# A change to a kernel

A Trainium2 kernel in raw Bass. Each change is traced through the code before it is run; then its result is given, and at the end why.

## The inputs

From the reference program:

~~~python
kernel_name = 'mk_gnn_preln_d1_gnn_r8_4cb004'
~~~

The reference program's inputs, by name, type and shape:

~~~text
x: float32 [6250, 96]
src: int32 [100000]
dst: int32 [100000]
edge_attr_4: float32 [100000, 4]
L0_gnn_W_node: float32 [96, 96]
L0_gnn_b_node: float32 [96]
L0_gnn_g_node: float32 [96]
L0_gnn_beta_node: float32 [96]
L0_gnn_W_edge: float32 [4, 96]
L0_gnn_b_edge: float32 [96]
L0_gnn_g_edge: float32 [96]
L0_gnn_beta_edge: float32 [96]
L0_gnn_W_msg: float32 [288, 96]
L0_gnn_b_msg: float32 [96]
L0_gnn_g_msg: float32 [96]
L0_gnn_beta_msg: float32 [96]
~~~

## The kernel

This version passes the check below. Parts that the changes do not touch are left out, as marked.

~~~python
import concourse.bass as bass
from concourse import mybir
from contextlib import ExitStack
N, E, C, EF = 6250, 100000, 96, 4
P = 128
TILE = P
TPG = 4
GROUP = TPG * TILE
NG = -(-E // GROUP)
NTILES = NG * TPG
LAST_EDGES = E - (NG - 1) * GROUP
LAST_TILES = -(-LAST_EDGES // TILE)
LAST_ROWS = LAST_EDGES - (LAST_TILES - 1) * TILE
EP = NG * GROUP
WIN = 96
NB = -(-(N + WIN) // P)
NP = NB * P
NQ = -(-NB // 4)
EPS = 1e-5
# ... lines 20 to 25 stand in the diff
RAW = 12
# ... lines 27 to 32 left out
GEN_WINS = -(-N // WIN)
M1 = C + 1
RAMP_AT = P
# ... lines 36 to 56 stand in the diff
        def sem(name):
            return ctx.enter_context(nc.semaphore(name))
        ring = sb("ring", [P, RING * TPG * C])
# ... lines 60 to 66 left out
        h_t, agg = big_a[:, :], big_a[0:M1, :]
        big_b = sb("big_b", [P, N])
        node_t, edge_f = big_b[0:C, :], big_b[:, 0:SPLIT_F]
# ... lines 70 to 115 stand in the diff
        consts_in = sem("consts_in")
        we_in = sem("we_in")
        dst_in = sem("dst_in")
        src_first = sem("src_first")
# ... lines 120 to 126 stand in the diff
        z_ready = sem("z_ready")
# ... lines 128 to 142 left out
        agg_zeroed = sem("agg_zeroed")
# ... lines 144 to 146 left out
        bad_ready = sem("bad_ready")
        bad_counted = sem("bad_counted")
        flag_ready = sem("flag_ready")
# ... lines 150 to 154 left out
        p1_x = [sem(f"p1_x{k}") for k in range(4)]
# ... lines 156 to 158 left out
        main_ready = sem("main_ready")
        gather_done = [sem(f"gather_done{k}") for k in range(4)]
        gathered = sem("gathered")
        x_main = [sem(f"x_main{k}") for k in range(2)]
# ... lines 163 to 179 stand in the diff
        gen_rows = sem("gen_rows")
# ... lines 181 to 183 left out
        gen_sum = sem("gen_sum")
# ... lines 185 to 196 stand in the diff
        out_made = sem("out_made")
# ... lines 198 to 202 left out
        def at(i, j):
            return i + j // BODY, j % BODY
        def num(i, j):
            return i * BODY + j
        def exists(i, j):
            return not isinstance(i, int) or 0 <= num(i, j) < NG
        def wait(eng, s, value):
            if not isinstance(value, int) or value > 0:
                eng.wait_ge(s, value)
        def tiles(i, j):
            return LAST_TILES if isinstance(i, int) and num(i, j) == NG - 1 else TPG
# ... lines 214 to 264 left out
        def _(sp):
# ... lines 266 to 268 left out
            sp.dma_start(src_idx[:, 0:RAW * TPG], src_cols[:, 0:RAW * TPG]).then_inc(src_first, 16)
            for c in range(NB // LN_CHUNK):
                b0 = c * LN_CHUNK
# ... lines 272 to 279 stand in the diff
                sp.dma_start(p_table[512 * q:512 * q + 128 * quad(q), :].rearrange("(b p) c -> p b c", p=P),
                             zn[:, 4 * q:4 * q + quad(q), :]).then_inc(p_stored, 16)
            for s, name in enumerate(("hi", "mid", "lo")):
                sp.wait_ge(split_step, 2 * s + 1)
                for k, (part, _) in enumerate(STACK):
# ... lines 285 to 296 stand in the diff
                        sp.dma_start(q_table[512 * q:512 * q + 128 * quad(q), :].rearrange("(b p) c -> p b c", p=P),
# ... lines 298 to 302 left out
            load_p1(P1_LOOPS, P1_TAIL)
# ... lines 304 to 320 stand in the diff
                def fast(i):
# ... lines 322 to 340 stand in the diff
                sp.wait_ge(out_ready, q + 1)
                sp.dma_start(out_t[:, 512 * q:512 * q + nodes(q)], node_t[:, 512 * q:512 * q + nodes(q)]).then_inc(
# ... lines 343 to 345 left out
        def _(pool):
# ... lines 347 to 350 left out
            def row_gather(tile, table, idx, done):
                nc.gpsimd.indirect_dma_start(
                    out=ring[:, tile * C:(tile + 1) * C], out_offset=None, in_=table,
                    in_offset=bass.IndirectOffsetOnAxis(ap=idx, axis=0)).then_inc(done, 16)
# ... lines 355 to 362 left out
            with pool.If(outside < 1):
                for g in range(RAW, NG + AHEAD):
# ... lines 365 to 372 left out
                    if h >= RAW:
                        pool.wait_ge(gather_done[h % 4], 64 * ((h - RAW) // 4) + 16 * tiles(0, h))
                        pool.sem_inc(gathered, 1)
            with pool.Else():
                pool.wait_ge(q_stored, 16 * NQ)
                pool.wait_ge(p_kept, NQ + RAW)
                with pool.Fori(0, NG) as g:
                    pool.wait_ge(gen_turn, g + 1)
                    pool.wait_ge(gen_dst, g * 32 + 32)
# ... lines 382 to 395 stand in the diff
            def keep_p(q):
                act.wait_ge(p_made, q + 1)
                nc.scalar.copy(rows_of(q).rearrange("p b c -> p (b c)"), pc[:, q % 2, 0:C * quad(q)]).then_inc(p_kept, 1)
            def split(s):
                act.wait_ge(split_step, 2 * s) if s else act.wait_ge(edge_in, 16)
                nc.scalar.copy(splits[:, s, :], edge_f).then_inc(split_step, 1)
# ... lines 402 to 408 left out
            def ln_root(c):
                _, b0, n = ln_blocks(c)
# ... lines 411 to 413 left out
            for c in range(N_LN):
                rows, b0, n = ln_blocks(c)
                act.wait_ge(z_scales, c + 1)
                for b in range(ln_by_act(c)):
                    last = nc.scalar.activation(rows[:, b, :], rows[:, b, :], ACT.Identity,
                                                bias=ln_shift[:, b0 + b:b0 + b + 1],
                                                scale=ln_rstd[:, b0 + b:b0 + b + 1])
                last.then_inc(z_by_act, 1)
# ... lines 422 to 429 left out
            split(1)
# ... lines 431 to 440 stand in the diff
            def p1_unit(i, k):
                u = i * 4 + k
                act.wait_ge(p1_lin, u + 1)
                wait(act, p1_stat, u - 1)
                nc.scalar.activation(r_sb[0:C, k % 2, :], (pa, pb)[k % 2][0:C, :, :].rearrange("c a b -> c (a b)"),
                                     ACT.Relu).then_inc(p1_relu, 1)
# ... lines 447 to 465 left out
            nc.scalar.sqrt(sc[:, 4:6], sc[:, 2:4]).then_inc(sqrt_done, 1)
            act.wait_ge(flag_ready, 1)
            outside = act.value_load(flag[0:1, 0:1], min_val=0, max_val=2 * P)
            act.wait_ge(main_ready, 1)
            with act.If(outside < 1):
                def keep_edges(i, j):
                    i, j = at(i, j)
                    if not exists(i, j):
                        return
# ... lines 475 to 496 stand in the diff
                def fast(i):
                    for j in range(BODY):
# ... lines 499 to 501 left out
            with act.Else():
                with act.Fori(0, NG) as g:
# ... lines 504 to 513 stand in the diff
        def _(pe):
            pe.wait_ge(consts_in, 16)
            def turn(q):
# ... lines 517 to 520 left out
                wait(pe, h_kept, q - 1 if q < NQ else q)
                for b in range(quad(q)):
                    last = nc.tensor.transpose(turned(q)[:, 128 * b:128 * b + 128], rows_of(q)[:, b, :], ident[:, :])
                last.then_inc(z_turned, 1)
            def table(q, w, made):
                for b in range(quad(q)):
                    last = nc.tensor.matmul(pc[:, q % 2, C * b:C * b + C], h_of(q)[:, 128 * b:128 * b + 128], w[:, :],
                                            start=True, stop=True)
                last.then_inc(made, 1)
            turn(0)
            pe.wait_ge(h_zeroed, 16)
            for q in range(NQ):
# ... lines 533 to 535 left out
                wait(pe, p_kept, q - 1)
# ... lines 537 to 543 stand in the diff
            def p1_unit(i, k):
                u = i * 4 + k
# ... lines 546 to 552 stand in the diff
                    turn(q)
# ... lines 554 to 558 left out
                for q in p1_quads(i, k):
                    wait(pe, q_kept, q - 1)
# ... lines 561 to 570 left out
            def keep_clock(n):
                for _ in range(n):
                    nc.tensor.matmul(pa[:, 1, :], ident_b[:, :], xs[:, 1, 0:GROUP], start=True, stop=True)
            pe.wait_ge(flag_ready, 1)
            outside = pe.value_load(flag[0:1, 0:1], min_val=0, max_val=2 * P)
            pe.wait_ge(main_ready, 1)
            with pe.If(outside < 1):
                def edges(i, j):
# ... lines 579 to 581 left out
                    g, n = num(i, j), tiles(i, j)
# ... lines 583 to 612 stand in the diff
                    pe.wait_ge(msg_relu, g + 1)
# ... lines 614 to 620 stand in the diff
                edges(0, 1)
                products(0, 0)
                def fast(i):
                    for j in range(BODY):
                        edges(i, j + 2)
                        products(i, j + 1)
                        if isinstance(i, int) and num(i, j) >= NG - 2:
# ... lines 628 to 663 stand in the diff
                                 start=True, stop=True).then_inc(out_made, 1)
        @block.vector
        def _(dve):
            steps = [0]
            def link(ins):
                steps[0] += 1
# ... lines 670 to 682 stand in the diff
                if c < N_LN:
# ... lines 684 to 686 left out
                for b in range(n):
                    last = V.bn_stats(ln_st[:, b0 + b, :], rows[:, b, :])
# ... lines 689 to 697 left out
            def ln_apply(c):
# ... lines 699 to 705 left out
                for b in range(ln_by_act(c), n):
                    last = V.tensor_scalar(rows[:, b, :], rows[:, b, :], ln_mean[:, b0 + b:b0 + b + 1],
# ... lines 708 to 720 left out
            V.tensor_copy(ident_b[:, :], ident[:, :])
            link(V.tensor_copy(we_split[:, 0, :], we5[:, :]))
            link(V.tensor_tensor(we5[:, :], we5[:, :], we_split[:, 0, :], ALU.subtract))
# ... lines 724 to 746 stand in the diff
                if c + 1 < N_LN + N_RAW_EARLY:
                    ln_stats(c + 1)
                ln_apply(c)
            def p1_body(i, units=4):
                for k in range(units):
                    u = i * 4 + k
                    dve.wait_ge(p1_relu, u + 1)
                    for half in range(2):
                        n = LAST_EDGES if isinstance(i, int) and 2 * u + half == NG - 1 else GROUP
                        last = V.bn_stats(edge_st[:, bass.ds(u * 2 + half, 1), :].rearrange("c a s -> c (a s)"),
# ... lines 757 to 764 left out
                V.bn_stats(node_st[:, bass.ds(i, 1), :].rearrange("c a s -> c (a s)"),
                           node_t[:, bass.ds(i * MLP_CHUNK, MLP_CHUNK)]).then_inc(node_stat, 1)
# ... lines 767 to 769 left out
            dve.wait_ge(p1_stat, NG // 2)
            link(V.bn_aggr(sc[:, 0:2], edge_st[:, :, :].rearrange("c g s -> c (g s)")))
            V.tensor_scalar(sc[:, 2:3], sc[:, 1:2], EPS, None, ALU.add)
            V.tensor_scalar(sc[:, 3:4], sc[:, 7:8], EPS, None, ALU.add).then_inc(sqrt_asked, 1)
            dve.wait_ge(sqrt_done, 1)
# ... lines 775 to 781 stand in the diff
                            ALU.subtract).then_inc(shift_ready, 1)
# ... lines 783 to 791 stand in the diff
                dve.wait_ge(res_in, i * 16 + 16)
                V.scalar_tensor_tensor(part, part, sc[:, 10:11], res[:, 0:n], ALU.mult,
                                       ALU.add).then_inc(node_added, 1)
            outside = dve.value_load(flag[0:1, 0:1], min_val=0, max_val=2 * P)
            with dve.If(outside < 1):
                def build_hot(i, j):
                    i, j = at(i, j)
# ... lines 799 to 812 stand in the diff
                        return
                    g, n = num(i, j), tiles(i, j) * C
                    dve.wait_ge(pre_summed, g + 1)
                    dve.wait_ge(gathered, g + 1)
                    V.tensor_tensor(pc[:, j % 2, 0:n], pc[:, j % 2, 0:n],
# ... lines 818 to 854 stand in the diff
                    V.tensor_tensor(pc[:, 0, 0:TPG * C], pc[:, 0, 0:TPG * C], ring[:, 0:TPG * C],
                                    ALU.add).then_inc(gen_step, 1)
# ... lines 857 to 870 stand in the diff
                    V.memset(flag[0:1, 0:1], 0).then_inc(gen_turn, 1)
# ... lines 872 to 879 stand in the diff
            dve.wait_ge(sqrt_done, 2)
            link(V.reciprocal(sc[:, 12:13], sc[:, 12:13]))
            link(V.tensor_tensor(sc[:, 8:9], sc[:, 12:13], vec[:, G_MSG:G_MSG + 1], ALU.mult))
            V.tensor_scalar(fold[:, 0:C], ident[0:C, 0:C], sc[:, 8:9], None, ALU.mult)
            link(V.tensor_tensor(sc[:, 9:10], sc[:, 0:1], sc[:, 8:9], ALU.mult))
            V.tensor_tensor(fold[:, C:M1], vec[:, BT_MSG:BT_MSG + 1], sc[:, 9:10],
                            ALU.subtract).then_inc(fold_ready, 1)
            dve.wait_ge(fold_turned, 1)
            V.tensor_copy(s_diag[:, :], pa[0:M1, 0, 0:C]).then_inc(diag_kept, 1)
            dve.wait_ge(node_added, LOOPS)
            for q in range(NQ):
                dve.wait_ge(out_made, q + 1)
                part = node_t[:, 512 * q:512 * q + nodes(q)]
                V.scalar_tensor_tensor(part, out_bank(q), sc[:, 14:15], part, ALU.add,
                                       ALU.add).then_inc(out_ready, 1)
def kernel(**inputs):
# ... lines 896 to 899 left out
    x, src, dst, ea = (_np.asarray(inputs[k]) for k in ("x", "src", "dst", "edge_attr_4"))
    w = {k[7:]: _np.asarray(v) for k, v in inputs.items() if k.startswith("L0_gnn_")}
    x_pad = _np.zeros((NP, C), x.dtype)
    x_pad[:N] = x
    src_pad = _np.full(IDX_W * TILE, N, src.dtype)
# ... lines 905 to 910 stand in the diff
    packed = _np.zeros((P, PACKED), _np.float32)
    packed[:, 0:P] = _np.eye(P)
    packed[:, RAMP_AT:RAMP_AT + WIN] = _np.arange(WIN)
    for k, part in enumerate((w["W_node"], w["W_msg"][:C], w["W_msg"][C:2 * C], w["W_msg"][2 * C:])):
        packed[:C, WN_AT + k * C:WN_AT + (k + 1) * C] = part
# ... lines 916 to 921 stand in the diff
    w_edge[1:, :C] = w["W_edge"]
    arrays = {
        "x_rows": x,
        "x_nodes": x_pad.reshape(NB, P, C).transpose(1, 0, 2),
# ... lines 926 to 932 stand in the diff
# ... lines 933 to 938 left out
    args.append(nc.dram_tensor("out_t", (C, N), _mybir.dt.float32, kind="ExternalOutput").ap())
# ... lines 940 to 942 left out
~~~

## The check

Each version is built for the chip and then run in the instruction-level simulator with its race detector on. The run must end, and the outputs must be finite and agree with the reference within bounds. A version can fail by a data race, a semaphore race, a deadlock, NaN or inf, wrong values, a read of memory that it has not written, or a refusal by the build. The simulator fills memory that was never written with NaN and refuses most reads of bytes that still belong to an earlier tile. The race detector takes semaphore waits and drains, with what follows from them, as order. Queue order serves between TensorE's matmuls and transposes, except in the row-tile case below; on another engine it does not order a compute instruction's write after an earlier compute instruction's read, whatever the distance. It also counts as data races, when nothing orders them, two engines on one PSUM bank and 32-partition quadrant, reads included; two matmuls from different row tiles of one tiling mode into one bank and quadrant; and two Pool instructions in which different Q7 cores both read or both write the same 16 partitions, the cores being counted from each operand's start partition. A wait on an engine's compute instruction covers its earlier compute instructions. Most reads of SBUF or PSUM bytes last written under another tensor's name are refused, padding included.

## Change 1, to the kernel above

~~~diff
--- before.py
+++ after.py
@@ -20,6 +20,11 @@
 STACK = (("hi", "hi"), ("hi", "mid"), ("hi", "lo"), ("mid", "hi"), ("mid", "mid"), ("lo", "hi"))
 EROWS = EF + 1
 KROWS = len(STACK) * EROWS
+TWIN = 30
+REL_T, REL_G = KROWS, KROWS + 3
+KX = KROWS + 6
+ROWS, ROW_F = EP // 1024, 1024
+ROW_LAST = E - (ROWS - 1) * ROW_F
 SPLIT_F = EROWS * EP // P
 BODY = 4
 LOOPS = NG // BODY
@@ -36,21 +41,23 @@
 WN_AT = RAMP_AT + WIN
 BM_AT = WN_AT + 4 * C
 VEC_AT = BM_AT + C
-PACKED = VEC_AT + 7
+HOT_AT = VEC_AT + 7
+PACKED = HOT_AT + TWIN + WIN
 P1_LOOPS = NG // 8
 P1_TAIL = NG % 8 // 2
 Q_LOOPS = 3
 RAW_LOOPS = 3
 P1_PEELED = Q_LOOPS + RAW_LOOPS
 MLP_CHUNK = N // (P1_LOOPS + 1)
-MW = C + 1 + C
-W_GATHER, W_SUMS, W_SCALES, W_DIAG = (8, 4), 5, 9, 2
-def graph_layer(nc, x_rows, x_nodes, x_t, src_cols, dst_cols, group_base, edge_rows, packed, w_edge, out_t):
+HW = WIN + C + 1
+W_GATHER, W_SCALES, W_DIAG = (8, 4), 9, 2
+def graph_layer(nc, x_rows, x_nodes, x_t, src_cols, dst_cols, dst_rows, row_bases, tile_bases, edge_rows, packed, w_edge,
+                out_t):
     fp32, bf16, i32 = mybir.dt.float32, mybir.dt.bfloat16, mybir.dt.int32
     ALU, ACT, AX = mybir.AluOpType, mybir.ActivationFunctionType, mybir.AxisListType.X
     p_table = nc.dram_tensor("p_table", (NP, C), fp32, kind="Internal").ap()
     q_table = nc.dram_tensor("q_table", (NP, C), fp32, kind="Internal").ap()
-    x_stack = nc.dram_tensor("x_stack", (KROWS, EP), bf16, kind="Internal").ap()
+    x_stack = nc.dram_tensor("x_stack", (KX, EP), bf16, kind="Internal").ap()
     with ExitStack() as ctx:
         def sb(name, shape, dt=fp32):
             return ctx.enter_context(nc.sbuf_tensor(name, shape, dt))
@@ -70,46 +77,48 @@
         res = sb("res", [C, NODE_CHUNK])
         xs = sb("xs", [P, 4, 2 * GROUP], bf16)
         src_idx = sb("src_idx", [P, NTILES], i32)
-        dst_rel = sb("dst_rel", [P, NG, TPG])
-        base_b = sb("base_b", [P, NG], i32)
-        hot = sb("hot", [P, 4, TPG, WIN])
-        dst_i = hot[:, :, :, :].bitcast(i32).rearrange("p a t w -> p (a t w)")
-        dst_i2 = hot[:, 2:4, :, :].bitcast(i32).rearrange("p a t w -> p (a t w)")
+        bases = sb("bases", [1, NG + NTILES], i32)
+        row_base = sb("row_base", [ROWS, 10], i32)
         r_sb = sb("r_sb", [P, 2, 2 * GROUP])
+        rel, rel_sq = r_sb[0:ROWS, 0, :], r_sb[0:ROWS, 1, :]
+        hm = sb("hm", [P, BODY, TPG, HW])
+        rel_out = hm[:, :, :, :].rearrange("p j t w -> p (j t w)").bitcast(bf16)[0:ROWS, 0:6 * ROW_F].rearrange(
+            "p (k f) -> p k f", k=6)
+        w3q = sb("w3q", [P, BODY, TPG, C])
+        dst_i = w3q[:, :, :, :].rearrange("p j t c -> p (j t c)").bitcast(i32)[0:ROWS, 0:ROW_F]
         hot_n = sb("hot_n", [P, 2, GROUP])
-        msg = sb("msg", [P, 2, TPG, MW])
-        acc = sb("acc", [P, TPG, MW])
+        zeros = sb("zeros", [P, NP // 10])
+        gram = sb("gram", [M1, M1])
+        gen_i = sb("gen_i", [P, TPG], i32)
+        far4 = sb("far4", [P, TPG])
         edge_st = sb("edge_st", [C, NG, 6])
         node_st = sb("node_st", [C, P1_LOOPS + 1, 6])
         ln_buf = sb("ln_buf", [P, 2, 6 * (NB + RAW * TPG)])
         ln_st = ln_buf[:, 0, :].rearrange("p (b s) -> p b s", s=6)
         ln_w = ln_buf[:, 1, :].rearrange("p (s b) -> p s b", s=6)
-        hot_b = ln_buf[:, :, :].rearrange("p a f -> p (a f)")[:, 0:2 * TPG * WIN].bitcast(bf16).rearrange(
-            "p (a t w) -> p a t w", a=4, w=WIN)
         ident_b = sb("ident_b", [P, P], bf16)
-        q_win = sb("q_win", [P, 4, C])
         ones = sb("ones", [P, 1])
         pk = sb("pk", [P, PACKED])
         ident, ramp = pk[:, 0:P], pk[:, RAMP_AT:RAMP_AT + WIN]
         wn, w1, w2 = (pk[:, WN_AT + k * C:WN_AT + (k + 1) * C] for k in range(3))
         w3 = pk[0:C, WN_AT + 3 * C:WN_AT + 4 * C]
         bm_row, vec = pk[0:M1, BM_AT:BM_AT + C], pk[0:C, VEC_AT:VEC_AT + 7]
-        w3c = sb("w3c", [P, C])
         we5 = sb("we5", [EROWS, M1])
         we_split = sb("we_split", [EROWS, 3, M1], bf16)
-        we_stack = sb("we_stack", [P, M1], bf16)
+        we_stack = sb("we_stack", [P, P], bf16)
+        hot_coef = sb("hot_coef", [P, WIN], bf16)
         sc = sb("sc", [C, 16])
         t_col = sb("t_col", [C, M1])
         fold = sb("fold", [C, M1])
+        diag = sb("diag", [C, C])
         s_diag = sb("s_diag", [M1, C])
-        bad = sb("bad", [P, 4])
+        bad = sb("bad", [P, 8])
         flag = sb("flag", [1, 1], i32)
         ln_rstd, ln_mean, ln_shift = ln_w[:, 3, :], ln_w[:, 4, :], ln_w[:, 5, :]
         pa = ctx.enter_context(nc.psum_tensor("pa", [P, 2, 512], fp32))
         pb = ctx.enter_context(nc.psum_tensor("pb", [P, 2, 512], fp32))
         pc = ctx.enter_context(nc.psum_tensor("pc", [P, 2, 512], fp32))
         pd = ctx.enter_context(nc.psum_tensor("pd", [P, 2, 512], fp32))
-        pb_b = pb[:, :, :].bitcast(bf16)
         B_NODE, G_NODE, BT_NODE, G_EDGE, BT_EDGE, G_MSG, BT_MSG = range(7)
         x_in = [sem(f"x_in{c}") for c in range(NB // LN_CHUNK)]
         edge_in = sem("edge_in")
@@ -120,7 +129,8 @@
         src_in = sem("src_in")
         zeroed = sem("zeroed")
         h_zeroed = sem("h_zeroed")
-        rows_cleared = sem("rows_cleared")
+        rel_ready = sem("rel_ready")
+        rel_stored = sem("rel_stored")
         dve_step = sem("dve_step")
         ln_var = sem("ln_var")
         ln_sqrt = sem("ln_sqrt")
@@ -163,17 +173,14 @@
         q_in = [sem(f"q_in{k}") for k in range(4)]
         edge_lin = sem("edge_lin")
         edge_relu = sem("edge_relu")
-        turn_built = sem("turn_built")
+        hot_lin = sem("hot_lin")
         hot_built = sem("hot_built")
-        hot_turned = sem("hot_turned")
-        hot_kept = sem("hot_kept")
         pre_summed = sem("pre_summed")
         pre_added = sem("pre_added")
         msg_relu = sem("msg_relu")
-        msg_square = sem("msg_square")
         win_summed = sem("win_summed")
         win_added = sem("win_added")
-        acc_added = sem("acc_added")
+        gram_added = sem("gram_added")
         node_added = sem("node_added")
         gen_turn = sem("gen_turn")
         gen_x = sem("gen_x")
@@ -185,12 +192,11 @@
         gen_dst = sem("gen_dst")
         gen_pre = sem("gen_pre")
         gen_msg = sem("gen_msg")
-        gen_square = sem("gen_square")
+        gen_gram = sem("gen_gram")
         gen_hot = sem("gen_hot")
         gen_win = sem("gen_win")
         gen_step = sem("gen_step")
         messages_done = sem("messages_done")
-        sums_made = sem("sums_made")
         fold_ready = sem("fold_ready")
         fold_turned = sem("fold_turned")
         diag_kept = sem("diag_kept")
@@ -272,8 +278,7 @@
                 sp.dma_start(zn[:, b0:b0 + LN_CHUNK, :], x_nodes[:, b0:b0 + LN_CHUNK, :]).then_inc(x_in[c], 16)
             sp.wait_ge(zeroed, 1)
             sp.dma_start(big_a[C:P, :].rearrange("c (a b) -> c a b", b=NP // 10),
-                         acc[0:P - C, :, :].rearrange("c t m -> c (t m)")[:, 0:NP // 10].unsqueeze(1).to_broadcast(
-                             [P - C, 10, NP // 10])).then_inc(h_zeroed, 16)
+                         zeros[0:P - C, :].unsqueeze(1).to_broadcast([P - C, 10, NP // 10])).then_inc(h_zeroed, 16)
             sp.dma_start(edge_f, edge_rows).then_inc(edge_in, 16)
             for q in range(NQ):
                 sp.wait_ge(p_kept, q + 1)
@@ -285,12 +290,15 @@
                     if part == name:
                         sp.dma_start(stack_rows(k), splits[:, s, :]).then_inc(stack_stored, 16)
             sp.wait_ge(stack_stored, 16 * len(STACK))
-            sp.wait_ge(rows_cleared, 1)
+            sp.wait_ge(rel_ready, 1)
+            for k in range(6):
+                sp.dma_start(x_stack[KROWS + k:KROWS + k + 1, :].rearrange("r (p f) -> p (r f)", p=ROWS),
+                             rel_out[:, k, :]).then_inc(rel_stored, 16)
             def load_p1(i, units=4):
                 for k in range(units):
                     u = i * 4 + k
                     wait(sp, p1_lin, u - 3)
-                    sp.dma_start(xs[0:KROWS, k, :], x_stack[:, bass.ts(u, 2 * GROUP)]).then_inc(p1_x[k], 16)
+                    sp.dma_start(xs[0:KROWS, k, :], x_stack[0:KROWS, bass.ts(u, 2 * GROUP)]).then_inc(p1_x[k], 16)
                 if isinstance(i, int) and 0 < i <= Q_LOOPS:
                     for q in [q for j in range(4) for q in p1_quads(i - 1, j)]:
                         sp.wait_ge(q_kept, q + 1)
@@ -304,17 +312,17 @@
             sp.wait_ge(node_made, P1_LOOPS + 1)
             sp.wait_ge(zeroed, 1)
             sp.dma_start(agg[0:C, :].rearrange("c (a b) -> c a b", b=NP // 10),
-                         acc[0:C, :, :].rearrange("c t m -> c (t m)")[:, 0:NP // 10].unsqueeze(1).to_broadcast(
-                             [C, 10, NP // 10])).then_inc(agg_zeroed, 16)
+                         zeros[0:C, :].unsqueeze(1).to_broadcast([C, 10, NP // 10])).then_inc(agg_zeroed, 16)
             sp.dma_start(agg[C:M1, :].rearrange("c (a b) -> c a b", b=NP // 16),
-                         acc[C:M1, :, :].rearrange("c t m -> c (t m)")[:, 0:NP // 16].unsqueeze(1).to_broadcast(
-                             [1, 16, NP // 16])).then_inc(agg_zeroed, 16)
+                         zeros[C:M1, 0:NP // 16].unsqueeze(1).to_broadcast([1, 16, NP // 16])).then_inc(agg_zeroed, 16)
             def load_res(i):
                 wait(sp, node_added, i)
                 n = node_cols(i)
                 sp.dma_start(res[:, 0:n], x_t[:, bass.ds(i * NODE_CHUNK, n)]).then_inc(res_in, 16)
             sp.wait_ge(p1_lin, NG // 2)
             sp.wait_ge(q_stored, 16 * NQ)
+            sp.wait_ge(rel_stored, 16 * 6)
+            sp.wait_ge(main_ready, 1)
             sp.wait_ge(flag_ready, 1)
             outside = sp.value_load(flag[0:1, 0:1], min_val=0, max_val=2 * P)
             with sp.If(outside < 1):
@@ -322,19 +330,22 @@
                     for j in range(BODY):
                         g = num(i, j)
                         if j % 2 == 0:
-                            wait(sp, edge_lin, g - 2)
-                            sp.dma_start(xs[0:KROWS, j // 2, :], x_stack[:, bass.ds(g * GROUP, 2 * GROUP)]).then_inc(
+                            wait(sp, hot_lin, g - 2)
+                            sp.dma_start(xs[0:KX, j // 2, :], x_stack[:, bass.ds(g * GROUP, 2 * GROUP)]).then_inc(
                                 x_main[j // 2], 16)
                         wait(sp, pre_summed, g - 3)
-                        base = sp.value_load(base_b[0:1, bass.ds(g, 1)], min_val=0, max_val=N - 1)
-                        sp.dma_start(q_win[0:WIN, j, :], q_table[bass.ds(base, WIN), :]).then_inc(q_in[j], 16)
+                        _, at_node = nc.values_load_multi_w_load_instructions(
+                            bases[0:1, bass.ds(g * TPG + NG, TPG)], [mybir.EngineType.SP], min_val=0, max_val=N - 1)
+                        for t in range(tiles(i, j)):
+                            sp.dma_start(w3q[M1:M1 + TWIN, j, t, :], q_table[bass.ds(at_node[t], TWIN), :]).then_inc(
+                                q_in[j], 16)
                     load_res(i)
                 passes(sp, fast)
             with sp.Else():
                 with sp.Fori(0, NG) as g:
                     sp.wait_ge(gen_turn, g + 1)
-                    sp.dma_start(xs[0:KROWS, 0, 0:GROUP], x_stack[:, bass.ds(g * GROUP, GROUP)]).then_inc(gen_x, 16)
-                    sp.dma_start(dst_i2[:, 0:TPG], dst_cols[:, bass.ds(g * TPG, TPG)]).then_inc(gen_dst, 16)
+                    sp.dma_start(xs[0:KX, 0, 0:GROUP], x_stack[:, bass.ds(g * GROUP, GROUP)]).then_inc(gen_x, 16)
+                    sp.dma_start(gen_i[:, :], dst_cols[:, bass.ds(g * TPG, TPG)]).then_inc(gen_dst, 16)
                     sp.dma_start(src_idx[:, 0:TPG], src_cols[:, bass.ds(g * TPG, TPG)]).then_inc(gen_dst, 16)
                 passes(sp, load_res)
             for q in range(NQ):
@@ -382,14 +393,15 @@
                     pool.sem_inc(gen_claimed, 1)
                     for t in range(TPG):
                         row_gather(t, p_table, src_idx[:, t:t + 1], gen_rows)
-                        row_gather(TPG + t, q_table, dst_i2[:, t:t + 1], gen_rows)
+                        row_gather(TPG + t, q_table, gen_i[:, t:t + 1], gen_rows)
         @block.scalar
         def _(act):
             act.dma_start(src_idx[:, RAW * TPG:NTILES], src_cols[:, RAW * TPG:NTILES]).then_inc(src_in, 16)
             act.dma_start(pk[:, :], packed).then_inc(consts_in, 16)
             act.dma_start(we5[:, :], w_edge).then_inc(we_in, 16)
-            act.dma_start(dst_i[:, 0:NTILES], dst_cols).then_inc(dst_in, 16)
-            act.dma_start(base_b[:, :], group_base.partition_broadcast(P)).then_inc(dst_in, 16)
+            act.dma_start(dst_i, dst_rows).then_inc(dst_in, 16)
+            act.dma_start(row_base[:, :], row_bases).then_inc(dst_in, 16)
+            act.dma_start(bases[:, :], tile_bases).then_inc(dst_in, 16)
             def keep_h(q):
                 act.wait_ge(z_turned, q + 1)
                 nc.scalar.activation(h_of(q)[0:C, :], turned(q), ACT.Relu).then_inc(h_kept, 1)
@@ -431,10 +443,9 @@
             split(2)
             for c in range(N_LN, N_LN + N_RAW_EARLY):
                 ln_root(c)
-            act.wait_ge(rows_cleared, 1)
             act.wait_ge(we_ready, 1)
             for k, (_, part) in enumerate(STACK):
-                act.dma_start(we_stack[k * EROWS:(k + 1) * EROWS, :],
+                act.dma_start(we_stack[k * EROWS:(k + 1) * EROWS, 0:M1],
                               we_split[:, ("hi", "mid", "lo").index(part), :]).then_inc(we_placed, 16)
             act.wait_ge(p_stored, 16 * NQ)
             act.wait_ge(split_step, 5)
@@ -475,22 +486,17 @@
                     g, n = num(i, j), tiles(i, j) * TILE
                     act.wait_ge(edge_lin, g + 1)
                     wait(act, pre_summed, g - 1)
-                    nc.scalar.activation(r_sb[0:M1, j % 2, 0:n], pa[0:M1, j % 2, 0:n], ACT.Relu).then_inc(edge_relu, 1)
-                    act.wait_ge(hot_turned, g + 1)
-                    nc.scalar.copy(hot_n[0:WIN, j % 2, 0:n], pb_b[0:WIN, j % 2, 0:n]).then_inc(hot_kept, 1)
+                    nc.scalar.activation(r_sb[:, j % 2, 0:n], pa[:, j % 2, 0:n], ACT.Relu).then_inc(edge_relu, 1)
                 def keep_messages(i, j):
                     i, j = at(i, j)
                     if not exists(i, j):
                         return
                     g, n = num(i, j), tiles(i, j)
-                    wait(act, win_summed, g - 1)
-                    wait(act, acc_added, g - 1)
+                    wait(act, win_summed, g - 3)
                     act.wait_ge(pre_added, g + 1)
-                    nc.scalar.activation(msg[:, j % 2, 0:n, 0:C],
+                    nc.scalar.activation(hm[:, j, 0:n, WIN:WIN + C],
                                          pc[:, j % 2, 0:n * C].rearrange("p (t c) -> p t c", c=C),
                                          ACT.Relu).then_inc(msg_relu, 1)
-                    act.wait_ge(msg_relu, g + 1)
-                    nc.scalar.square(msg[:, j % 2, 0:n, M1:MW], msg[:, j % 2, 0:n, 0:C]).then_inc(msg_square, 1)
                 keep_edges(0, 0)
                 keep_edges(0, 1)
                 keep_messages(0, 0)
@@ -504,10 +510,9 @@
                     act.wait_ge(gen_lin, g + 1)
                     nc.scalar.activation(r_sb[0:M1, 0, 0:GROUP], pa[0:M1, 0, :], ACT.Relu).then_inc(gen_relu, 1)
                     act.wait_ge(gen_pre, g + 1)
-                    nc.scalar.activation(msg[:, 0, :, 0:C], pc[:, 0, 0:TPG * C].rearrange("p (t c) -> p t c", c=C),
+                    nc.scalar.activation(hm[:, 0, :, WIN:WIN + C],
+                                         pc[:, 0, 0:TPG * C].rearrange("p (t c) -> p t c", c=C),
                                          ACT.Relu).then_inc(gen_msg, 1)
-                    act.wait_ge(gen_msg, g + 1)
-                    nc.scalar.square(msg[:, 0, :, M1:MW], msg[:, 0, :, 0:C]).then_inc(gen_square, 1)
             act.wait_ge(sqrt_asked, 2)
             nc.scalar.sqrt(sc[:, 12:13], sc[:, 11:12]).then_inc(sqrt_done, 1)
         @block.tensor
@@ -537,7 +542,7 @@
                 table(q, w1, p_made)
                 if q == NQ - 1:
                     pe.wait_ge(bad_ready, 1)
-                    nc.tensor.matmul(pd[0:1, 0, 0:2], ones[:, :], bad[:, 2:4], start=True,
+                    nc.tensor.matmul(pd[0:1, 0, 0:4], ones[:, :], bad[:, 4:8], start=True,
                                      stop=True).then_inc(bad_counted, 1)
             pe.wait_ge(p_kept, NQ)
             pe.wait_ge(we_placed, 16 * len(STACK))
@@ -546,7 +551,7 @@
                 pe.wait_ge(p1_x[k], i * 16 + 16)
                 wait(pe, p1_relu, u - 1)
                 for half in range(2):
-                    last = nc.tensor.matmul((pa, pb)[k % 2][0:M1, half, :], we_stack[:, :],
+                    last = nc.tensor.matmul((pa, pb)[k % 2][0:M1, half, :], we_stack[:, 0:M1],
                                             xs[:, k, half * GROUP:(half + 1) * GROUP], start=True, stop=True)
                 last.then_inc(p1_lin, 1)
                 for q in p1_raw_turn(i, k):
@@ -583,30 +588,27 @@
                     if j % 2 == 0:
                         pe.wait_ge(x_main[j // 2], i * 16 + 16)
                     wait(pe, edge_relu, g - 1)
-                    nc.tensor.matmul(pa[0:M1, j % 2, 0:n * TILE], we_stack[:, :],
+                    nc.tensor.matmul(pa[:, j % 2, 0:n * TILE], we_stack[:, :],
                                      xs[:, j // 2, j % 2 * GROUP:j % 2 * GROUP + n * TILE],
                                      start=True, stop=True).then_inc(edge_lin, 1)
-                    pe.wait_ge(turn_built, g + 1)
-                    wait(pe, hot_kept, g - 1)
+                    wait(pe, hot_built, g - 1)
                     for t in range(n):
-                        last = nc.tensor.transpose(pb_b[0:WIN, j % 2, t * TILE:(t + 1) * TILE], hot_b[:, j, t, :],
-                                                   ident_b[:, :])
-                    last.then_inc(hot_turned, 1)
+                        at_edge = j % 2 * GROUP + t * TILE
+                        last = nc.tensor.matmul(pb[:, j % 2, t * WIN:(t + 1) * WIN],
+                                                xs[:, j // 2, at_edge:at_edge + TILE], hot_coef[:, :],
+                                                start=True, stop=True)
+                    last.then_inc(hot_lin, 1)
                 def products(i, j):
                     i, j = at(i, j)
                     if not exists(i, j):
                         return
                     g, n = num(i, j), tiles(i, j)
                     pe.wait_ge(edge_relu, g + 1)
-                    pe.wait_ge(hot_kept, g + 1)
-                    pe.wait_ge(q_in[j], i * 16 + 16)
+                    pe.wait_ge(q_in[j], i * (16 * TPG) + 16 * n)
                     wait(pe, msg_relu, g - 1)
                     for t in range(n):
-                        out = pc[:, j % 2, t * C:(t + 1) * C]
-                        nc.tensor.matmul(out, r_sb[:, j % 2, t * TILE:(t + 1) * TILE], w3c[:, :],
-                                         start=True, stop=False)
-                        last = nc.tensor.matmul(out, hot_n[:, j % 2, t * TILE:(t + 1) * TILE], q_win[:, j, :],
-                                                start=False, stop=True)
+                        last = nc.tensor.matmul(pc[:, j % 2, t * C:(t + 1) * C], r_sb[:, j % 2, t * TILE:(t + 1) * TILE],
+                                                w3q[:, j, t, :], start=True, stop=True)
                     last.then_inc(pre_summed, 1)
                 def window_sum(i, j):
                     g, n = num(i, j), tiles(i, j)
@@ -614,7 +616,7 @@
                     wait(pe, win_added, g - 1)
                     pe.wait_ge(hot_built, g + 1)
                     for t in range(n):
-                        last = nc.tensor.matmul(pd[0:M1, j % 2, 0:WIN], msg[:, j % 2, t, 0:M1], hot[:, j, t, :],
+                        last = nc.tensor.matmul(pd[0:M1, j % 2, 0:HW], hm[:, j, t, WIN:HW], hm[:, j, t, :],
                                                 start=(t == 0), stop=(t == n - 1))
                     last.then_inc(win_summed, 1)
                 edges(0, 0)
@@ -628,36 +630,34 @@
                             keep_clock(W_GATHER[num(i, j) - (NG - 2)])
                         window_sum(i, j)
                 passes(pe, fast)
-                keep_clock(W_SUMS)
             with pe.Else():
                 with pe.Fori(0, NG) as g:
                     pe.wait_ge(gen_turn, g + 1)
                     pe.wait_ge(gen_x, g * 16 + 16)
-                    nc.tensor.matmul(pa[0:M1, 0, :], we_stack[:, :], xs[:, 0, 0:GROUP],
+                    nc.tensor.matmul(pa[0:M1, 0, :], we_stack[:, 0:M1], xs[:, 0, 0:GROUP],
                                      start=True, stop=True).then_inc(gen_lin, 1)
                     pe.wait_ge(gen_relu, g + 1)
                     for t in range(TPG):
-                        last = nc.tensor.matmul(pc[:, 0, t * C:(t + 1) * C], r_sb[:, 0, t * TILE:(t + 1) * TILE],
-                                                w3c[:, :], start=True, stop=True)
+                        last = nc.tensor.matmul(pc[:, 0, t * C:(t + 1) * C], r_sb[0:M1, 0, t * TILE:(t + 1) * TILE],
+                                                w3q[0:M1, 0, 0, :], start=True, stop=True)
                     last.then_inc(gen_sum, 1)
+                    pe.wait_ge(gen_msg, g + 1)
+                    for t in range(TPG):
+                        last = nc.tensor.matmul(pd[0:M1, 1, 0:M1], hm[:, 0, t, WIN:HW], hm[:, 0, t, WIN:HW],
+                                                start=(t == 0), stop=(t == TPG - 1))
+                    last.then_inc(gen_gram, 1)
                     with pe.Fori(0, GEN_WINS) as w:
-                        pe.wait_ge(gen_msg, g + 1)
                         pe.wait_ge(gen_hot, g * GEN_WINS + w + 1)
                         for t in range(TPG):
-                            last = nc.tensor.matmul(pd[0:M1, 0, 0:WIN], msg[:, 0, t, 0:M1], hot[:, 0, t, :],
+                            last = nc.tensor.matmul(pd[0:M1, 0, 0:WIN], hm[:, 0, t, WIN:HW], hm[:, 0, t, 0:WIN],
                                                     start=(t == 0), stop=(t == TPG - 1))
                         last.then_inc(gen_win, 1)
-            pe.wait_ge(messages_done, 1)
-            for k, lo in ((0, 0), (1, M1)):
-                for t in range(TPG):
-                    last = nc.tensor.matmul(pd[0:C, 0, k:k + 1], acc[:, t, lo:lo + C], ones[:, :],
-                                            start=(t == 0), stop=(t == TPG - 1))
-            last.then_inc(sums_made, 1)
             keep_clock(W_SCALES)
             pe.wait_ge(fold_ready, 1)
             nc.tensor.transpose(pa[0:M1, 0, 0:C], fold[:, :], ident[0:C, 0:C]).then_inc(fold_turned, 1)
             keep_clock(W_DIAG)
             pe.wait_ge(diag_kept, 1)
+            pe.wait_ge(messages_done, 1)
             for q in range(NQ):
                 wait(pe, out_ready, q - 3)
                 nc.tensor.matmul(out_bank(q), s_diag[:, :], agg[:, 512 * q:512 * q + nodes(q)],
@@ -670,13 +670,14 @@
                 ins.then_inc(dve_step, 1)
                 dve.wait_ge(dve_step, steps[0])
             V = nc.vector
-            V.memset(acc[:, :, :], 0.0).then_inc(zeroed, 1)
+            V.memset(zeros[:, :], 0.0).then_inc(zeroed, 1)
             V.memset(ones[:, :], 1.0)
             V.memset(t_col[:, :], 0.0)
             V.memset(we_stack[:, :], 0.0)
             V.memset(xs[:, :, :], 0.0)
-            V.memset(w3c[:, :], 0.0)
-            V.memset(q_win[:, :, :], 0.0)
+            V.memset(hot_coef[:, :], 0.0)
+            V.memset(gram[:, :], 0.0)
+            V.memset(hot_n[:, :, :], 0.0)
             V.memset(bad[:, :], 0.0)
             def ln_stats(c):
                 rows, b0, n = ln_blocks(c)
@@ -724,23 +725,30 @@
             link(V.tensor_copy(we_split[:, 1, :], we5[:, :]))
             link(V.tensor_tensor(we5[:, :], we5[:, :], we_split[:, 1, :], ALU.subtract))
             V.tensor_copy(we_split[:, 2, :], we5[:, :]).then_inc(we_ready, 1)
-            dve.wait_ge(dst_in, 32)
-            rel = dst_rel[:, :, :].rearrange("p g t -> p (g t)")
-            far = msg[:, :, :, :].rearrange("p a t w -> p (a t w)")[:, 0:NTILES]
-            link(V.tensor_tensor(dst_rel[:, :, :], dst_i[:, 0:NTILES].rearrange("p (g t) -> p g t", t=TPG),
-                                 base_b[:, :].unsqueeze(2).to_broadcast([P, NG, TPG]), ALU.subtract))
-            full = (NG - 1) * TPG + LAST_TILES - 1
-            link(V.tensor_scalar(far, rel, -(WIN - 1) / 2.0, None, ALU.add))
-            link(V.tensor_tensor(far, far, far, ALU.mult))
-            V.tensor_reduce(bad[:, 0:1], far[:, 0:full], AX, ALU.max)
-            link(V.tensor_copy(bad[0:LAST_ROWS, 1:2], far[0:LAST_ROWS, full:full + 1]))
-            V.tensor_scalar(bad[:, 2:4], bad[:, 0:2], (WIN / 2.0) ** 2, None, ALU.is_gt).then_inc(bad_ready, 1)
-            for k in range(2):
-                V.memset(msg[:, k, :, C:M1], 1.0)
-            V.memset(r_sb[:, :, :], 0.0)
-            V.memset(hot_n[:, :, :], 0.0).then_inc(rows_cleared, 1)
+            V.tensor_copy(we_stack[0:KX, M1:M1 + TWIN], pk[0:KX, HOT_AT:HOT_AT + TWIN])
+            V.tensor_copy(hot_coef[0:KX, :], pk[0:KX, HOT_AT + TWIN:HOT_AT + TWIN + WIN])
+            dve.wait_ge(dst_in, 48)
+            for k, (at_base, n_base, window) in enumerate(((0, 8, TWIN), (8, 2, WIN))):
+                steps_f = ROW_F // n_base
+                link(V.tensor_tensor(rel.rearrange("p (b f) -> p b f", b=n_base),
+                                     dst_i.rearrange("p (b f) -> p b f", b=n_base),
+                                     row_base[:, at_base:at_base + n_base].unsqueeze(2).to_broadcast(
+                                         [ROWS, n_base, steps_f]), ALU.subtract))
+                V.tensor_copy(rel_out[:, 3 * k, :], rel)
+                link(V.tensor_tensor(rel_sq, rel, rel, ALU.mult))
+                link(V.tensor_copy(rel_out[:, 3 * k + 1, :], rel_sq))
+                link(V.tensor_tensor(rel_out[:, 3 * k + 2, :], rel_sq, rel_out[:, 3 * k + 1, :], ALU.subtract))
+                link(V.tensor_scalar(rel, rel, -(window - 1) / 2.0, None, ALU.add))
+                link(V.tensor_tensor(rel, rel, rel, ALU.mult))
+                V.tensor_reduce(bad[0:ROWS, 2 * k:2 * k + 1], rel[:, 0:ROW_LAST], AX, ALU.max)
+                link(V.tensor_reduce(bad[0:ROWS - 1, 2 * k + 1:2 * k + 2], rel[0:ROWS - 1, ROW_LAST:ROW_F], AX, ALU.max))
+                last = V.tensor_scalar(bad[:, 4 + 2 * k:6 + 2 * k], bad[:, 2 * k:2 * k + 2], (window / 2.0) ** 2, None,
+                                       ALU.is_gt)
+            last.then_inc(bad_ready, 1)
+            dve.sem_inc(rel_ready, 1)
+            V.memset(w3q[:, :, :, :], 0.0)
             dve.wait_ge(bad_counted, 1)
-            V.tensor_reduce(flag[0:1, 0:1], pd[0:1, 0, 0:2], AX, ALU.max).then_inc(flag_ready, 1)
+            V.tensor_reduce(flag[0:1, 0:1], pd[0:1, 0, 0:4], AX, ALU.max).then_inc(flag_ready, 1)
             take_off(1)
             ln_stats(N_LN)
             for c in range(N_LN, N_LN + N_RAW_EARLY):
@@ -775,7 +783,8 @@
             link(V.reciprocal(sc[:, 4:6], sc[:, 4:6]))
             V.tensor_tensor(sc[:, 8:9], sc[:, 4:5], vec[:, G_EDGE:G_EDGE + 1], ALU.mult)
             link(V.tensor_tensor(sc[:, 10:11], sc[:, 5:6], vec[:, G_NODE:G_NODE + 1], ALU.mult))
-            V.tensor_scalar(w3c[0:C, :], w3[:, :], sc[:, 8:9], None, ALU.mult)
+            V.tensor_scalar(w3q[0:C, :, :, :].rearrange("p j t c -> p (j t) c"),
+                            w3.unsqueeze(1).to_broadcast([C, BODY * TPG, C]), sc[:, 8:9], None, ALU.mult)
             V.tensor_tensor(sc[:, 9:10], sc[:, 0:1], sc[:, 8:9], ALU.mult)
             link(V.tensor_tensor(sc[:, 13:14], sc[:, 6:7], sc[:, 10:11], ALU.mult))
             V.tensor_tensor(t_col[:, C:M1], vec[:, BT_EDGE:BT_EDGE + 1], sc[:, 9:10],
@@ -783,9 +792,14 @@
             link(V.tensor_tensor(sc[:, 14:15], vec[:, BT_NODE:BT_NODE + 1], sc[:, 13:14], ALU.subtract))
             V.memset(fold[:, :], 0.0)
             dve.wait_ge(agg_zeroed, 32)
+            dve.wait_ge(rel_stored, 16 * 6)
+            V.memset(hm[:, :, :, HW - 1:HW], 1.0)
             dve.wait_ge(p_kept, NQ + RAW)
             dve.wait_ge(shift_made, 1)
-            V.tensor_tensor(w3c[C:M1, :], pd[C:M1, 0, 0:C], bm_row[C:M1, :], ALU.add).then_inc(main_ready, 1)
+            V.tensor_tensor(w3q[C:M1, :, :, :].rearrange("p j t c -> p (j t) c"),
+                            pd[C:M1, 0, 0:C].unsqueeze(1).to_broadcast([1, BODY * TPG, C]),
+                            bm_row[C:M1, :].unsqueeze(1).to_broadcast([1, BODY * TPG, C]),
+                            ALU.add).then_inc(main_ready, 1)
             def add_node(i):
                 n = node_cols(i)
                 part = node_t[:, bass.ds(i * NODE_CHUNK, n)]
@@ -799,14 +813,10 @@
                     if not exists(i, j):
                         return
                     g, n = num(i, j), tiles(i, j)
-                    wait(dve, hot_turned, g - 3)
-                    rel = dst_rel[:, bass.ds(g, 1), 0:n].rearrange("p a t -> p (a t)").unsqueeze(2).to_broadcast(
-                        [P, n, WIN])
-                    V.tensor_tensor(hot_b[:, j, 0:n, :], rel, ramp[:, :].unsqueeze(1).to_broadcast([P, n, WIN]),
-                                    ALU.is_equal).then_inc(turn_built, 1)
+                    dve.wait_ge(hot_lin, g + 1)
                     wait(dve, win_summed, g - 3)
-                    V.tensor_tensor(hot[:, j, 0:n, :], rel, ramp[:, :].unsqueeze(1).to_broadcast([P, n, WIN]),
-                                    ALU.is_equal).then_inc(hot_built, 1)
+                    V.tensor_scalar(hm[:, j, 0:n, 0:WIN], pb[:, j % 2, 0:n * WIN].rearrange("p (t w) -> p t w", w=WIN),
+                                    0.0, None, ALU.max).then_inc(hot_built, 1)
                 def add_gathered(i, j):
                     i, j = at(i, j)
                     if not exists(i, j):
@@ -818,37 +828,33 @@
                                     ring[:, bass.ds((g % RING) * (TPG * C), n)], ALU.add).then_inc(pre_added, 1)
                 def add_sums(i, j, base):
                     g, n = num(i, j), tiles(i, j)
-                    dve.wait_ge(msg_square, g + 1)
-                    wait(dve, acc_added, g)
-                    V.tensor_tensor(acc[:, 0:n, :], acc[:, 0:n, :], msg[:, j % 2, 0:n, :],
-                                    ALU.add).then_inc(acc_added, 1)
-                    if isinstance(g, int) and g == NG - 1:
-                        dve.wait_ge(acc_added, NG)
-                        dve.wait_ge(win_added, NG - 1)
-                        dve.sem_inc(messages_done, 1)
                     dve.wait_ge(win_summed, g + 1)
+                    wait(dve, gram_added, g)
+                    V.tensor_tensor(gram[:, :], gram[:, :], pd[0:M1, j % 2, WIN:HW], ALU.add).then_inc(gram_added, 1)
                     wait(dve, win_added, g)
                     V.tensor_tensor(agg[:, bass.ds(base, WIN)], agg[:, bass.ds(base, WIN)], pd[0:M1, j % 2, 0:WIN],
                                     ALU.add).then_inc(win_added, 1)
-                for j in range(3):
+                for j in range(2):
                     build_hot(0, j)
                 add_gathered(0, 0)
                 def fast(i):
                     for j in range(BODY):
-                        base = dve.value_load(base_b[0:1, bass.ds(num(i, j), 1)], min_val=0, max_val=N - 1)
-                        build_hot(i, j + 3)
+                        base = dve.value_load(bases[0:1, bass.ds(num(i, j), 1)], min_val=0, max_val=N - 1)
+                        build_hot(i, j + 2)
                         add_gathered(i, j + 1)
                         add_sums(i, j, base)
                         if j == 1:
                             add_node(i)
                 passes(dve, fast)
+                dve.wait_ge(gram_added, NG)
+                dve.wait_ge(win_added, NG)
+                dve.sem_inc(messages_done, 1)
             with dve.Else():
                 dve.wait_ge(src_in, 16)
                 dve.sem_inc(gen_turn, 1)
-                far4 = bad[:, 0:TPG]
                 with dve.Fori(0, NG) as g:
                     dve.wait_ge(gen_dst, g * 32 + 32)
-                    V.tensor_copy(far4, dst_i2[:, 0:TPG]).then_inc(gen_step, 1)
+                    V.tensor_copy(far4[:, :], gen_i[:, :]).then_inc(gen_step, 1)
                     dve.wait_ge(gen_sum, g + 1)
                     dve.wait_ge(gen_rows, g * (32 * TPG) + 32 * TPG)
                     per = GEN_WINS * 2 + 3
@@ -857,14 +863,14 @@
                     dve.wait_ge(gen_step, g * per + 2)
                     V.tensor_tensor(pc[:, 0, 0:TPG * C], pc[:, 0, 0:TPG * C], ring[:, TPG * C:2 * TPG * C],
                                     ALU.add).then_inc(gen_pre, 1)
-                    dve.wait_ge(gen_square, g + 1)
-                    V.tensor_tensor(acc[:, :, :], acc[:, :, :], msg[:, 0, :, :], ALU.add).then_inc(gen_step, 1)
+                    dve.wait_ge(gen_gram, g + 1)
+                    V.tensor_tensor(gram[:, :], gram[:, :], pd[0:M1, 1, 0:M1], ALU.add).then_inc(gen_step, 1)
                     with dve.Fori(0, GEN_WINS) as w:
-                        V.tensor_tensor(hot[:, 0, :, :], far4.unsqueeze(2).to_broadcast([P, TPG, WIN]),
+                        V.tensor_tensor(hm[:, 0, :, 0:WIN], far4[:, :].unsqueeze(2).to_broadcast([P, TPG, WIN]),
                                         ramp[:, :].unsqueeze(1).to_broadcast([P, TPG, WIN]),
                                         ALU.is_equal).then_inc(gen_hot, 1)
                         dve.wait_ge(gen_win, g * GEN_WINS + w + 1)
-                        V.tensor_scalar(far4, far4, -float(WIN), None, ALU.add).then_inc(gen_step, 1)
+                        V.tensor_scalar(far4[:, :], far4[:, :], -float(WIN), None, ALU.add).then_inc(gen_step, 1)
                         V.tensor_tensor(agg[:, bass.ds(w * WIN, WIN)], agg[:, bass.ds(w * WIN, WIN)],
                                         pd[0:M1, 0, 0:WIN], ALU.add).then_inc(gen_step, 1)
                         dve.wait_ge(gen_step, g * per + w * 2 + 5)
@@ -872,8 +878,10 @@
                 dve.wait_ge(gen_turn, NG + 1)
                 passes(dve, add_node)
                 dve.sem_inc(messages_done, 1)
-            dve.wait_ge(sums_made, 1)
-            link(V.tensor_scalar(sc[:, 0:2], pd[0:C, 0, 0:2], 1.0 / E, None, ALU.mult))
+            link(V.tensor_tensor(diag[:, :], gram[0:C, 0:C], ident[0:C, 0:C], ALU.mult))
+            link(V.tensor_reduce(sc[:, 1:2], diag[:, :], AX, ALU.add))
+            V.tensor_scalar(sc[:, 0:1], gram[0:C, C:M1], 1.0 / E, None, ALU.mult)
+            link(V.tensor_scalar(sc[:, 1:2], sc[:, 1:2], 1.0 / E, None, ALU.mult))
             link(V.tensor_tensor(sc[:, 2:3], sc[:, 0:1], sc[:, 0:1], ALU.mult))
             link(V.tensor_tensor(sc[:, 3:4], sc[:, 1:2], sc[:, 2:3], ALU.subtract))
             V.tensor_scalar(sc[:, 11:12], sc[:, 3:4], 0.0, EPS, ALU.max, ALU.add).then_inc(sqrt_asked, 1)
@@ -905,6 +913,12 @@
     src_pad[:E] = src
     dst_pad = _np.full(EP, N, dst.dtype)
     dst_pad[:E] = dst
+    dst_far = _np.full(EP, 4 * N, dst.dtype)
+    dst_far[:E] = dst
+    row_bases = _np.concatenate([dst_far[::TILE].reshape(ROWS, 8), dst_far[::GROUP].reshape(ROWS, 2)], axis=1)
+    dst_zero = _np.zeros(EP, dst.dtype)
+    dst_zero[:E] = dst
+    bases = _np.concatenate([dst_zero[::GROUP], dst_zero[::TILE]])[None, :]
     rows = _np.zeros((EROWS, EP), ea.dtype)
     rows[0, :E] = 1.0
     rows[1:, :E] = ea.T
@@ -916,6 +930,13 @@
     packed[C, BM_AT:BM_AT + C] = w["b_msg"]
     for k, name in enumerate(("b_node", "g_node", "beta_node", "g_edge", "beta_edge", "g_msg", "beta_msg")):
         packed[:C, VEC_AT + k] = w[name]
+    for at, rel, n in ((HOT_AT, REL_T, TWIN), (HOT_AT + TWIN, REL_G, WIN)):
+        w_at = _np.arange(n)
+        low = (1 - w_at * w_at) % 64
+        packed[0, at:at + n] = 1 - w_at * w_at - low
+        packed[EROWS, at:at + n] = low
+        packed[rel, at:at + n] = 2 * w_at
+        packed[rel + 1:rel + 3, at:at + n] = -1.0
     w_edge = _np.zeros((EROWS, M1), _np.float32)
     w_edge[0, :C] = w["b_edge"]
     w_edge[0, C] = 1.0
@@ -926,7 +947,9 @@
         "x_t": x.T,
         "src_cols": src_pad.reshape(IDX_W, TILE).T,
         "dst_cols": dst_pad.reshape(NTILES, TILE).T,
-        "group_base": dst_pad[::GROUP],
+        "dst_rows": dst_far.reshape(ROWS, ROW_F),
+        "row_bases": row_bases,
+        "tile_bases": bases,
         "edge_rows": rows.reshape(P, SPLIT_F),
         "packed": packed,
         "w_edge": w_edge,
~~~

### Trace

1. Hunks in order.
- Constants: TWIN=30, REL_T=30, REL_G=33, KX=36, ROWS=98, ROW_F=1024, ROW_LAST=672, HW=193; `PACKED` grows by 126.
- `x_stack` becomes [36, EP].
- SBUF: `dst_rel`, `base_b`, `hot`, `msg`, `acc`, `q_win`, `w3c` go. `bases`, `row_base`, `hm`, `w3q`, `zeros`, `gram`, `gen_i`, `far4`, `hot_coef`, `diag` come. `rel`/`rel_sq` lie in `r_sb`, `rel_out` in `hm`, `dst_i` in `w3q`.
- Semaphores: `rows_cleared`, `turn_built`, `hot_turned`, `hot_kept`, `msg_square`, `acc_added`, `gen_square`, `sums_made` go; `rel_ready`, `rel_stored`, `hot_lin`, `gram_added`, `gen_gram` come.
- SP: zero sources, six rel stores, KX-row loads, a q window per tile. ACT: three `dst_in` loads, 128-row relu, no copy or square.
- PE: 128-row edge product, one-hot product into `pb`, one product per tile into `pc`, 193-column window product into `pd`.
- DVE: rel rows, `hm` hot part by max, `gram` sums, new tail. Host: new index arrays and packed columns.

2. Do the one-hot values hold? Column w sees 1-w² split over rows 0 and 5, both the "hi" copy of the ones row, plus 2w·rel, minus the two parts of rel². The sum is 1-(w-rel)², which is 1 at w=rel and at most 0 elsewhere. The high part is a multiple of 64 up to about 9024 (141 steps, 8 bits), `low` is below 64, 2w ≤ 190. For rel ≤ 95, rel² ≤ 9025 leaves a remainder of at most 32. All are exact in bf16, and max with 0 gives an exact hot row.

3. Padding. Group 195 holds 160 edges, so two tiles, the second with 32 real rows. Padded edges have a zero ones row and rel about 25000 minus a node number, so 2w·rel-rel² is hugely negative and finite: no hot entry in either window. Their bias row is 0 too, since `w_edge[0, C]` multiplies that zero. The gathered row N comes from a padded node as before; the padded x rows are zero, while the left-out table lines decide the rest. Tiles 2 and 3 are never multiplied.

4. Window check. `rel[:, 0:ROW_LAST]` covers 672 columns of all 98 rows, and columns 672 to 1023 cover rows 0..96: exactly 100000 edges. rel=-1 gives 15.5²=240.25 > 225, so it flags; rel=29 gives 14.5², which does not. `bad` rows not written were cleared by the memset. The count is within `max_val`.

5. DVE hazards in the rel loop. The Trainium skill says a same-engine read after write on VectorE needs a semaphore. The `rel` write is linked; `rel_out[:, 3 * k, :]` only reads it and is covered by the next link; `rel_sq`, its bf16 copy and the difference are linked; the first reduce is covered by the linked second one. The k=1 rewrite of `rel` follows links that cover every k=0 reader.

6. `dve.sem_inc(rel_ready, 1)` is not attached to an instruction. Could it run ahead of the `rel_out` writes? The last of them is in a `link`, whose wait the DVE sequencer passed earlier. The early memsets of `xs` and `we_stack` stand before the same waits. The store is safe.

7. `rows_cleared` is gone; its waiters need replacement. ACT's `we_stack` DMA waits on `we_ready`, attached to a DVE instruction behind the memset. SP's `xs` loads come behind `rel_ready`. The DVE copy to columns 97..126 precedes `bad_ready`, which PE awaits.

8. Aliases. `w3q` has 1536 words per partition, `dst_i` takes 1024; its last read is linked before `V.memset(w3q...)`. `rel_out` needs 6144 bf16 of `hm`'s 6176; DVE waits `rel_stored, 16 * 6` before the ones memset, and ACT's `hm` writes wait `main_ready`. ACT's p1 relu into `r_sb` follows a PE product behind `pe.wait_ge(bad_ready, 1)`, attached to the final reader. Every alias is under one tensor's name.

9. Is all of K=128 written? `r_sb` rows 0..127 come from a full relu; row 127 is 0, as column 127 of `we_stack` is zero. `w3q` rows 0..95 come from the scale, 96 from the main_ready add, 97..126 from DMA, 127 from the memset. `xs` rows 36..127 stay zero. Column 192 of `hm` is the ones memset. The add at `w3q[C:M1...]` takes one PSUM and one SBUF input at partition 96; legal.

10. SP loops. At g=0 nothing waits. At g=4, `hot_lin` ≥ 2 means groups 0 and 1 have left slot 0; at g=6, ≥ 4 frees slot 1. The `hot_lin` increment follows `edge_lin`'s product on PE. `w3q` slot j at g=4 waits `pre_summed` 1. `q_in[j]` wants 64 at i=0 and 48·64+32=3104 for group 195; the next trip's DMAs start only after the consumer, so no early share can fill the count. Row limit: 6249+30 < 6400. SP waits `rel_stored` and `main_ready` before any of this.

11. PSUM banks. `pb` uses 4·96=384 columns; PE at g waits `hot_built` g-1, so g-2 was read. `pd` uses 193 columns in bank j%2; window_sum waits `win_added` g-1, and the gram read precedes that DVE add. `pc` waits `msg_relu` g-1. `keep_clock` writes `pa` bank 1 after products(195) waited for `edge_relu` 196, so no reader remains there.

12. `hm` is four deep. DVE and ACT wait `win_summed` g-3; PE waits `msg_relu` and `hot_built` g+1. With ACT's second read and DVE's `acc` read removed, PE is the only reader.

13. Deadlock? DVE build_hot(g+2) needs PE edges(g+2), which needs `hot_built` g+1 and `edge_relu` g+1, both from groups up to g. PE then runs products(g+1), needing messages through g-1, then window_sum(g), needing add_gathered(g), done before build_hot(g+2). DVE add_sums(g) follows. SP's `load_res(1)` needs add_node(0), reached at j=1 of trip 0. No cycle shows.

14. Tail. DVE waits `gram_added, NG` and `win_added, NG` before releasing `messages_done`; `diag`, the reduce and the second `1.0 / E` scaling are linked. PE waits `messages_done` before reading `agg`. In the general path, gen steps count 1, 2, 3, then 2w+5 as `per` requires; gram uses `pd` bank 1 behind `gen_msg`.

15. Build. New SBUF is about 26.6 KB against 21.2 KB dropped; RING and other buffers are left out, so no total can be formed. `"r (p f) -> p (r f)"` merges a size-1 axis, and the multi-value load's behaviour is the builder's; nothing printed goes against either.

16. Weighing: no fault survives. The riskiest new access is the per-tile DMA into `w3q` rows 97..126, closed by `wait(sp, pre_summed, g - 3)` and `sp.wait_ge(main_ready, 1)`. The remaining risk is space or a builder rule. The forecast is a pass.

Verdict before the run: it passes the check (chance of passing: 80 in 100).

### Result

The version passed the check. It also gave the right result on a Trainium2 chip.

## Why change 1 passed

A near version failed with a data race:

~~~text
RaceCondition: Single-core race (core 0)
WRITE(xs) without proper synchronization with prior op READ(xs) which is PE instruction #476, but this WRITE is only synchronized with PE instructions through #475. The current op is SDMA packets on HWDGE queue of SP (qSPDynamicHW) engines 0,1,2,3,4,5,6,7,8,9,10,11 (#165 on engine 0).
Prior Instruction I-5022 :  PE Matmult out=[dt.float32@pb_set+512:[[1024, 128], [1, 96]]] in=[dt.bfloat16@hot_coef_set:[[96, 128], [1, 96]], dt.bfloat16@xs_set+512:[[4096, 128], [1, 128]]] start_tensor_calc=True stop_tensor_calc=True tile_size=(128, 128) tile_position=(0, 0) 
[cut]
~~~

From that version to this one:

~~~diff
--- before.py
+++ after.py
@@ -331,5 +331,5 @@
                         g = num(i, j)
                         if j % 2 == 0:
-                            wait(sp, edge_lin, g - 2)
+                            wait(sp, hot_lin, g - 2)
                             sp.dma_start(xs[0:KX, j // 2, :], x_stack[:, bass.ds(g * GROUP, 2 * GROUP)]).then_inc(
                                 x_main[j // 2], 16)
~~~

The likeliest place to break was the reload of `xs`. This change gives each `xs` half a second set of PE reads: after the edge product, which increments `edge_lin`, `edges` runs one `hot_coef` matmul per tile on the same columns, and only the last increments `hot_lin`. The reload now waits on `wait(sp, hot_lin, g - 2)`. At g=4 that is 2, so groups 0 and 1 have finished both uses of slot 0; at g=6 it is 4, for groups 2 and 3 in slot 1.

The near version waited on `edge_lin`. Its message names PE instruction #476, a READ of `xs_set+512` with `hot_coef_set`, output at `pb_set+512`: the first tile of an odd group's hot product in slot 0. The DMA was ordered only through #475, likely the edge product carrying `edge_lin`. Engines 0 to 11 fit a 36-row load (k=12), and of the two loads of that height only the main loop's runs beside `hot_coef` products, so the writer is the main-loop `xs[0:KX, ...]` load. Which trip is not printed; g=4 is likely.

The deciding rule, an increment covering its instruction and earlier ones but not later reads, comes from the check's stated rules and the message. The Trainium skill's TensorE page agrees: MATMULs complete in program order, so `hot_lin` covers the edge product too. The passing version was also right on the chip.

The trace in hindsight. Step 10 decided it, with "The `hot_lin` increment follows `edge_lin`'s product on PE".

Step 3 says padded edges have "rel about 25000 minus a node number". In tiles 2 and 3 of group 195 the tile base is itself 25000, so that tile-relative value is 0; the zero ones row still leaves no hot entry. Its "Tiles 2 and 3 are never multiplied" holds only for the main loop: `p1_unit` and the general path multiply whole groups.

Step 8 calls `bad_ready` "attached to the final reader". It sits on the `is_gt` instruction, which reads `bad`; the last reader of `rel` is the linked `tensor_reduce`. The order holds.

Step 3's gathered row N rests partly on left-out table lines. Step 15 left space and the multi-value load open; the build and run settle both.

To carry over. When a change gives a loaded buffer a second reader on the same engine, check that the reload's wait covers the last reader, not only the first.
